# A change to a kernel

A Trainium2 kernel in Tile. Each change is traced through the code before it is run; then its result is given, and at the end why.

## The inputs

From the reference program:

~~~python
kernel_name = 'mk_seq_postln_d2_jaxref_r4_7ae0bc'
~~~

The reference program's inputs, by name, type and shape:

~~~text
L0_attn_x: float32 [2, 1024, 512]
L0_attn_cos: float32 [1024, 32]
L0_attn_sin: float32 [1024, 32]
L0_attn_Wq: float32 [512, 512]
L0_attn_Wk: float32 [512, 512]
L0_attn_Wv: float32 [512, 512]
L0_attn_Wo: float32 [512, 512]
L0_ffn_gate_up_packed: int32 [2816, 64]
L0_ffn_gate_up_scales: float16 [4, 2816]
L0_ffn_down_packed: int32 [512, 176]
L0_ffn_down_scales: float16 [11, 512]
L1_attn_Wq: float32 [32, 512]
L1_attn_Wk: float32 [32, 512]
L1_attn_Wog: float32 [512, 512]
L1_attn_Wig: float32 [512, 512]
L1_attn_Wo: float32 [512, 512]
L1_attn_g_norm_w: float32 [512]
L1_ffn_router_weight: float32 [512]
L1_ffn_router_bias: float32 [1]
L1_ffn_w1: float32 [512, 2048]
L1_ffn_b1: float32 [2048]
L1_ffn_w2: float32 [2048, 512]
L1_ffn_b2: float32 [512]
~~~

## The kernel

This version passes the check below. Parts that the changes do not touch are left out, as marked.

~~~python
import contextlib
from contextlib import ExitStack
import numpy as np
import concourse.bass as bass
import concourse.tile as tile
from concourse import mybir
from concourse._compat import with_exitstack
F32 = mybir.dt.float32
F32R = mybir.dt.float32r
F16 = mybir.dt.float16
BF16 = mybir.dt.bfloat16
I32 = mybir.dt.int32
# ... lines 13 to 15 left out
PSUM = bass.MemoryType.PSUM
DRAM = bass.MemoryType.DRAM
P = 128
B, T, C = 2, 1024, 512
NB = 4
KC = C // P
I_FF = 1408
NI = I_FF // P
DFF = 2048
NF = DFF // P
TOPK = 512
ROW = C + 4
CH = 64
# ... lines 29 to 34 stand in the diff
    same = (tt // CH) == (ii // CH)
    mid = (ii // CH) * CH + CH // 2 - 1
    e1 = np.where(same & (tt > mid) & (tt <= ii), 1.0, 0.0)
# ... lines 38 to 40 left out
    parts = {
        "ident": np.eye(P),
# ... lines 43 to 51 left out
    at, n = {}, 0
    for name, a in parts.items():
        at[name] = (n, a.shape[1])
# ... lines 55 to 58 left out
_TABLE, _AT, _SHIFT = _constants()
@with_exitstack
def body(ctx: ExitStack, tc: tile.TileContext, a: dict, out: bass.AP):
    nc = tc.nc
    cpool = ctx.enter_context(tc.tile_pool(name="const", bufs=1))
    xpool = ctx.enter_context(tc.tile_pool(name="x", bufs=1))
    xtp = ctx.enter_context(tc.tile_pool(name="xT", bufs=1))
    wpool = ctx.enter_context(tc.tile_pool(name="w", bufs=1))
    sp = ctx.enter_context(tc.tile_pool(name="small", bufs=3))
    psum = ctx.enter_context(tc.tile_pool(name="psum", bufs=1, space=PSUM))
    dram = ctx.enter_context(tc.tile_pool(name="dram", bufs=1, space=DRAM))
    rings, turn_of = {"mm": range(4), "acc": range(4, 8)}, {"mm": 0, "acc": 0, "sum": 0, "free": 0}
    def bank(ring, name):
        i = rings[ring][turn_of[ring] % len(rings[ring])]
        turn_of[ring] += 1
        return psum.tile([P, 512], F32, tag=f"bank{i}", name=name)
    def mm_bank(name):
        return bank("mm", name)
    def acc_bank(name):
        return bank("acc", name)
# ... lines 79 to 85 stand in the diff
    def const(name):
        at, n = _AT[name]
        return table[:, at : at + n]
    ident = const("ident")
    def place_w(i, name):
        return wpool.tile([P, KC, C], F32, tag=f"A{i}", name=name)
    Wq, Wk, Wv, Wo = (place_w(i, name) for i, name in enumerate(("Wq", "Wk", "Wv", "Wo")))
    x_row = [xpool.tile([P, 4, ROW], F32, tag=f"x{i}", name=f"x{i}") for i in range(NB)]
    x_t = [x[:, :, :C] for x in x_row]
    def load_w(dst, name):
        nc.sync.dma_start(out=dst, in_=a[name].rearrange("(k p) o -> p k o", p=P))
    def xT_slot(i, name, dtype=F32):
        return xtp.tile([P, KC, 512], dtype, tag=f"xT{i}", name=name)
# ... lines 99 to 110 left out
    for k in range(KC):
        for half in ((slice(0, 256), slice(256, 512)) if k == 0 else (slice(0, 512),)):
            nc.sync.dma_start(out=Wk[:, k, half], in_=a["WkT"][k * P : (k + 1) * P, half])
        for part in ((slice(0, 128), slice(128, 256), slice(256, 512)) if k == 0 else (slice(0, 512),)):
            (nc.sync if part.start == 256 else nc.scalar).dma_start(out=t[:, k, part], in_=src[:, k, part])
    xT = {0: t}
    load_x(0)
    xT[1] = load_xT(1)
    shift = cpool.tile([P, 1], I32, name="shift")
# ... lines 120 to 126 stand in the diff
        nc.gpsimd.tensor_copy(
            x_row[blk][:, :, C:], const("place")[:, 4 * blk : 4 * blk + 4].unsqueeze(2).to_broadcast([P, 4, ROW - C])
        )
    gw = cpool.tile([P, KC], F32, name="gw")
    b1 = cpool.tile([P, NF], F32, name="b1")
    rw = cpool.tile([P, C], F32, name="rw")
    b2 = cpool.tile([P, C], F32, name="b2")
    rb = cpool.tile([P, 1], F32, name="rb")
    wqk = cpool.tile([P, KC, 64], F32, name="wqk")
    def load_rest():
# ... lines 137 to 142 stand in the diff
        nc.sync.dma_start(out=wqk[:, :, 0:32], in_=a["W1qT"].rearrange("(k p) o -> p k o", p=P))
        nc.sync.dma_start(out=wqk[:, :, 32:64], in_=a["W1kT"].rearrange("(k p) o -> p k o", p=P))
    def layernorm(x, mv, eps=1e-5, by=nc.vector):
        n = x.shape[1]
        rs = sp.tile([P, 4], F32, tag="rs", name="rs")
        nc.vector.tensor_scalar_add(rs[:, :n], mv[:, :, 1], eps)
        power = nc.gpsimd.tensor_tensor(rs[:, :n], rs[:, :n], const("mhalf")[:, :n], ALU.pow).ins
        for i in range(n):
            by.tensor_scalar(x[:, i], x[:, i], mv[:, i, 0:1], rs[:, i : i + 1], ALU.subtract, ALU.mult)
        return power
    def row_stats(mv, x):
        st = sp.tile([P, 6], F32, tag="st", name="st")
        nc.vector.bn_stats(st, x)
        nc.vector.bn_aggr(mv, st)
    last_turned = [None]
    def transposed(x, name, room=mm_bank):
        pt = room(name)
        for k in range(KC):
            ins = nc.tensor.transpose(pt[:, k * P : (k + 1) * P], x[:, k * P : (k + 1) * P], ident).ins
        last_turned[0] = ins
        return pt
    def split_tiles(blk):
        i, j = ((2, 2), (1, 0), (0, 1), (2, 2))[blk]
        hi = xT_slot(i, "x1Th", F32R)
        lo = wpool.tile([P, KC, 512], F32R, tag=f"A{j}", name="x1Tl")
        return hi, lo
    def split_quarter(parts, blk, i, room=mm_bank):
        hi, lo = (t[:, :, i * P : (i + 1) * P] for t in parts)
        pt = transposed(x_t[blk][:, i], "x1Tp", room).rearrange("p (k t) -> p k t", k=KC)
        nc.scalar.copy(hi, pt)
        nc.vector.tensor_sub(lo, pt, hi.bitcast(F32))
    def project(ps, lhs, w, start=True, stop=True):
        for k in range(KC):
            nc.tensor.matmul(ps, lhs[:, k], w[:, k], start=start and k == 0, stop=stop and k == KC - 1)
# ... lines 177 to 203 stand in the diff
    def unpack_some(n):
        for _ in range(n):
            job = next(to_unpack, None)
# ... lines 207 to 212 stand in the diff
            e = e.rearrange("p (r c) -> p r c", r=2)
        nc.scalar.activation(e, ps, AF.Relu, scale=-1.0)
        last_elu[0] = nc.scalar.activation(e, e, AF.Exp, scale=-1.0).ins
        anchor[0] = nc.vector.scalar_tensor_tensor(dst, ps, 0.0, e, ALU.max, ALU.add).ins
    ones = wk.tile([P, P], F32, name="ones", bufs=1)
    nc.vector.memset(ones, 1.0)
    idle = bank("acc", "idle")
    for _ in range(8):
        ins = nc.tensor.matmul(idle[:, :P], ones, ones, start=True, stop=True).ins
# ... lines 222 to 224 left out
    def new_pair(name):
        return wk.tile([P, 2, C], F32, tag="kq", name=name, bufs=3)
    pieces_of = lambda t: t.rearrange("p (k c) -> p k c", k=2)
    def sums_of_weights(w, rooms):
        B11, B12, B21, B22 = (w[:, 2 * e : 2 * e + 2, 256 * o : 256 * o + 256] for e in range(2) for o in range(2))
        T1, T2, T4, T3 = (*rooms, B12)[:4]
        for dst, x, y in ((T1, B12, B11), (T2, B22, T1), (T4, B21, T2), (T3, B22, B12)):
            nc.vector.tensor_sub(dst, x, y)
        return T1, T2, T3, T4
    def by_seven(x, w, T, rooms, pairs, ready):
        A11, A12, A21, A22 = (x[:, 2 * e : 2 * e + 2, 256 * t : 256 * t + 256] for t in range(2) for e in range(2))
        B11, B12, B21, B22 = (w[:, 2 * e : 2 * e + 2, 256 * o : 256 * o + 256] for e in range(2) for o in range(2))
        T1, T2, T3, T4 = T
        S1, S2, S3 = rooms
        def product(ps, a, b, first):
            with behind():
                for r in range(2):
                    for k in range(2):
                        ins = nc.tensor.matmul(
                            ps[:, 256 * r : 256 * r + 256], a[:, k, r * P : (r + 1) * P], b[:, k],
                            start=first and r == 0 and k == 0, stop=k == 1, skip_group_check=True,
                        ).ins
            last_pe[0] = ins
            return ps.rearrange("p (r c) -> p r c", r=2)
# ... lines 249 to 252 left out
        c11, c12, c21, c22 = (pairs[t][:, :, 256 * o : 256 * o + 256] for t in range(2) for o in range(2))
# ... lines 254 to 257 left out
        p2 = product(mm_bank("P2"), A12, B21, True)
# ... lines 259 to 264 left out
        p7 = product(side, S3, T3, True)
# ... lines 266 to 280 left out
    slices = lambda t, at, to: [pieces_of(t[:, i]) for i in range(at, to)]
    pairs_of, mv_of, G_of, acc_of, ksum_of = {}, {}, {}, {}, {}
    tile_of = lambda i: slice(i * P, (i + 1) * P)
# ... lines 284 to 307 left out
    def spread_ksum(b):
        sp_ = mm_bank("ksumb")
        with behind():
            last_pe[0] = nc.tensor.matmul(sp_, ones, ksum_of[b], start=True, stop=True).ins
        nc.scalar.copy(ksum_of[b].rearrange("p (j c d) -> p c j d", j=4, c=4), by_heads(sp_))
    by_heads = lambda x: x.rearrange("p (c j d) -> p c j d", c=4, j=4)
# ... lines 314 to 320 stand in the diff
            e = wk.tile([P, C], F32, tag="e", name="qk")
            nc.vector.tensor_mul(e, x, ksum_of[blk // 2])
            z = sp.tile([P, 16], F32, tag="z", name="z", bufs=2)
            nc.vector.tensor_reduce(z, e.rearrange("p (h d) -> p h d", d=32), AX.X, ALU.add)
            nc.vector.tensor_scalar_add(z, z, 1e-6)
            nc.vector.reciprocal(z, z)
            x3 = x.rearrange("p (h d) -> p h d", d=32)
            weighed[0] = nc.vector.tensor_mul(x3, x3, z.unsqueeze(2).to_broadcast([P, 16, 32])).ins
    weighed = [None]
    vkm_of, qT, TG, o_of, parts = {}, {}, {}, {}, []
    def values(b):
        vk = mm_bank("vk")
        with behind():
            for c in range(KC):
                cut = slice(c * P, (c + 1) * P)
# ... lines 336 to 339 left out
        nc.scalar.copy(vkm_of[b], vk.rearrange("p (c d) -> p c d", c=KC))
    def G_rows(b):
        gp = [acc_bank("gp") for _ in range(4)]
        quad = lambda i: slice(32 * i, 32 * i + 32)
        for j in range(4):
            for c in range(KC):
                with behind():
                    last_pe[0] = nc.tensor.matmul(
                        gp[j][quad(c)], vkm_of[b][quad(j), c, quad(j)], Wo[quad(j), c], start=True, stop=True
# ... lines 349 to 362 stand in the diff
        nc.scalar.copy(qT[blk][:, :, tile_of(i)], pt.rearrange("p (k t) -> p k t", k=KC))
    def o_products(blk):
        A11, A12, A21, A22 = (qT[blk][:, 2 * e : 2 * e + 2, 256 * t : 256 * t + 256] for t in range(2) for e in range(2))
        G = G_of[blk // 2]
        B11, _, B21, B22 = (G[:, 2 * e : 2 * e + 2, 256 * o : 256 * o + 256] for e in range(2) for o in range(2))
        (T1, T2, T3, T4), S1 = TG[blk // 2]
        S2 = pieces_of(wk.tile([P, 512], F32, tag="qS", name="qS", bufs=1))
        def product(ps, a, b, first, t, o):
            with behind():
                for r in range(2):
                    for k in range(2):
                        ins = nc.tensor.matmul(
                            ps[:, 256 * r : 256 * r + 256], a[:, k, r * P : (r + 1) * P], b[:, k],
                            start=first and r == 0 and k == 0, stop=k == 1, skip_group_check=True,
                        ).ins
            last_pe[0] = ins
            x = x_t[blk][:, 2 * t : 2 * t + 2, 256 * o : 256 * o + 256]
            nc.vector.tensor_add(x, x, ps.rearrange("p (r c) -> p r c", r=2))
# ... lines 381 to 400 left out
        mv = mv_of[blk] = sp.tile([P, 4, 2], F32, tag="mv", name="mv")
# ... lines 402 to 416 left out
            mv_of[blk] = sp.tile([P, 4, 2], F32, tag="mv", name="mv")
# ... lines 418 to 428 left out
    first = [mm_bank("kp") for _ in range(4)]
# ... lines 430 to 438 left out
    rings.update(mm=(0, 1), sum=(2, 3))
    turn_of.update(mm=0)
    Ts = {"k": sums_of_weights(Wk, slices(Tk, 0, 3))}
# ... lines 442 to 449 left out
        for _ in products:
# ... lines 451 to 467 left out
    job = lambda n: [lambda: unpack_some(n)]
# ... lines 469 to 472 left out
    step = lambda f, *x: [lambda: f(*x)]
    def all_free():
        rings["free"] = rings["mm"]
    for b in range(B):
        i, j = 2 * b, 2 * b + 1
        if b:
            run(
                k_products(i),
                turns(1, 0, 1) + job(1), job(1),
                turns(1, 2, 3) + some_o(1, 1) + job(1), some_o(1, 2) + job(1), some_o(1, 5) + job(1),
            )
        q_ready = [] if b else step(q_weights)
        run(
            k_products(j), [],
# ... lines 487 to 497 stand in the diff
            q_products(i, lambda t: weigh(i, t)), [],
            some_xk(j, 0, 1) + job(1 + b), some_xk(j, 2) + step(spread_ksum, b) + job(1), some_xk(j, 3) + job(1 + b),
        )
        if b == 0:
            xT[2] = load_xT(2)
        split = [step(split_some, n) if b else [] for n in range(4)]
        rings["free"] = (rings["sum"][(turn_of["sum"] + 1) % 2],)
# ... lines 505 to 513 left out
        if b == 0:
            xT[3] = load_xT(3)
# ... lines 516 to 519 left out
    late = mv_of[3]
    unpack_some(1000)
    sg = wk.tile([KC * FG, P], F32, name="sg", bufs=1)
    nc.gpsimd.tensor_copy(sg, gus)
# ... lines 524 to 532 stand in the diff
        if 0 in part:
            xT[blk] = xT_tile("x2T")
        for i in part:
            pt = transposed(x_t[blk][:, i], "x2Tp")
            nc.scalar.copy(xT[blk][:, :, i * P : (i + 1) * P], pt.rearrange("p (k t) -> p k t", k=KC))
        return last_turned[0]
    def logits(b, room):
        lT = mm_bank("lT")
        for k in range(KC):
            for g in range(2):
                with tc.issue_after(last_turned[0]):
                    last_turned[0] = nc.tensor.matmul(
                        lT[64 * g : 64 * g + 64], wqk[:, k], xT[2 * b + g][:, k], start=k == 0, stop=k == KC - 1
                    ).ins
        nc.scalar.copy(room, lT)
        return room
    def turned_logits(lT):
        lp = mm_bank("lp")
        for i in range(4):
            last_turned[0] = nc.tensor.transpose(lp[:, i * P : (i + 1) * P], lT[:, i * P : (i + 1) * P], ident).ins
        return lp
    class Gates:
        def __init__(self, lp, rooms):
# ... lines 556 to 569 left out
            nc.vector.tensor_reduce(den, q, AX.X, ALU.add)
            nc.vector.reciprocal(den, den)
            nc.vector.tensor_mul(q, q, den.unsqueeze(2).to_broadcast([P, 8, 32]))
        def decayed(self, kd, e):
            ep = mm_bank("ep")
            ins = nc.tensor.matmul(
                ep[:, :256], const("suf"), self.l.rearrange("p i d -> p (i d)"), start=True, stop=True
            ).ins
            nc.scalar.activation(e.rearrange("p i d -> p (i d)"), ep[:, :256], AF.Exp)
# ... lines 579 to 687 stand in the diff
                rs = roots[blk] = sp.tile([P, 4], F32, tag="rs", name="rs")
                nc.vector.tensor_scalar_add(rs, mv[:, :, 1], 1e-5)
                nc.gpsimd.tensor_tensor(rs, rs, const("mhalf"), ALU.pow)
# ... lines 691 to 789 stand in the diff
            n = int(np.prod(shape))
            x = big[:, at : at + n]
            if len(shape) == 1:
                return x
            return x.rearrange(f"p ({' '.join(names)}) -> p {' '.join(names)}", **dict(zip(names, shape)))
        def part(i, shape, name=None):
            return shaped(2048 * i, shape)
        gsums = [part(i, [2, KC, 256]) for i in range(3)]
        W1oT = part(3, [4, 512])
        kd_room, o_room = shaped(8192, [8, 32]), shaped(9216, [KC, 512])
# ... lines 800 to 807 left out
        def sums_of_gate():
            nc.vector.tensor_add(gS1, gA21, gA22)
            nc.vector.tensor_sub(gS2, gS1, gA11)
            nc.vector.tensor_sub(gS3, gA11, gA21)
            nc.vector.tensor_sub(gS4, gA12, gS2)
# ... lines 813 to 845 stand in the diff
    load_w(W1o, "W1oT")
    nc.sync.dma_start(out=w1, in_=a["w1"].rearrange("(k p) f -> p k f", p=P))
    jk = ctx.enter_context(tc.tile_pool(name="jk", bufs=2))
    s3 = ctx.enter_context(ExitStack())
    wk = s3.enter_context(tc.tile_pool(name="s3", bufs=1))
    NJ = NF // 2
# ... lines 852 to 858 left out
    new_state = lambda: wk.tile([P, C], F32, tag="S", name="S", bufs=3)
# ... lines 860 to 869 left out
    def scores(blk, gates, beside=None):
        if blk not in fronts:
# ... lines 872 to 892 left out
        sc = mm_bank("sc")
# ... lines 894 to 897 left out
        A = wk.tile([P, 4, P], F32, tag="A3", name="A3")
# ... lines 899 to 901 left out
        b, tiles = blk // 2, range(3 if blk % 2 else 4)
# ... lines 903 to 905 left out
        up = mm_bank("up3")
# ... lines 907 to 942 left out
                sq = jk.tile([P, 512], F32, tag="junk", name="sq")
# ... lines 944 to 950 left out
        ms = inv[blk] = sp.tile([P, 4], F32, tag="ms3", name="ms3")
        nc.vector.tensor_scalar(ms, mp[:, :4], 1.0 / C, 1e-5, ALU.mult, ALU.add)
        nc.gpsimd.tensor_tensor(ms, ms, const("mhalf"), ALU.pow)
# ... lines 954 to 976 left out
        def end(e):
            half = u.rearrange("p (m e) t -> p m e t", e=2)[:, :, e]
            if e == 0:
                nc.scalar.activation(half, half, AF.Silu)
            for m in range(2):
                f = 2 * m + e
                ins = nc.vector.scalar_tensor_tensor(
                    u[:, f], oT[blk][:, f], gw[:, f : f + 1], u[:, f], ALU.mult, ALU.mult
                ).ins
            return ins
        one, two = acc_bank("go"), acc_bank("go")
        p1 = product(one, gA11, x, 0, True)
        yield
        p5 = product(two, gS1, gT1, 0, True)
# ... lines 991 to 995 left out
        c11, c12, c21, c22 = (c[:, :, e, s] for e in range(2) for s in range(2))
# ... lines 997 to 999 left out
        p2 = lambda: nc.vector.tensor_add(c11, c11, product(acc_bank("go"), gA12, oT[blk], 0, True)).ins
        p7 = lambda: nc.vector.tensor_add(c22, c22, product(one, gS3, x, 1, False)).ins
        p3 = lambda: product(two, gS4, oT[blk], 1, False)
# ... lines 1003 to 1020 left out
        B11, B12, B21, B22 = (W1o.rearrange("p (m e) (o c) -> p m e o c", e=2, o=2)[:, :, e, o] for e in range(2) for o in range(2))
        Ts = [W1oT[:, i].rearrange("p (m c) -> p m c", m=2) for i in range(4)]
        for dst, x, y in ((Ts[0], B12, B11), (Ts[1], B22, Ts[0]), (Ts[3], B21, Ts[1]), (Ts[2], B22, B12)):
            nc.vector.tensor_sub(dst, x, y)
        return (B11, B21, B22), Ts
    def sums_of_u():
        A = uT[0].rearrange("p (m e) (s t) -> p m e s t", e=2, s=2)
        A11, A12, A21, A22 = (A[:, :, e, s] for s in range(2) for e in range(2))
# ... lines 1029 to 1031 left out
        ins = nc.vector.tensor_sub(A21, A11, A21).ins
        return (A11, A12, A21, A22), (S1, S2), ins
    def finish_by_seven(blk, u, w):
        (A11, A12, A21, A22), (S1, S2) = u
        (B11, B21, B22), (T1, T2, T3, T4) = w
# ... lines 1037 to 1051 left out
        grow, p2, side = acc_bank("grow3"), mm_bank("P2"), mm_bank("P7")
# ... lines 1053 to 1065 left out
        steps = [(i, n) for i in range(4) for n in range(4)]
# ... lines 1067 to 1071 left out
        mv = sp.tile([P, 4, 2], F32, tag="mv", name="mv")
# ... lines 1073 to 1077 left out
    def scored_rows(blk, mv=None):
        if mv is None:
            mv = sp.tile([P, 4, 2], F32, tag="mv", name="mv")
# ... lines 1081 to 1085 left out
            junk = jk.tile([P, C], F32, tag="junk", name="junk")
# ... lines 1087 to 1105 left out
        cnt = sp.tile([P, 8, 3], F32, tag="cnt", name="cnt", bufs=1)
# ... lines 1107 to 1110 left out
            cmp = jk.tile([P, T], BF16, tag="junk", name="cmp")
# ... lines 1112 to 1126 left out
        rows = []
# ... lines 1128 to 1139 left out
        mv = sp.tile([P, 4, 2], F32, tag="mv", name="mv")
# ... lines 1141 to 1144 left out
    def fetch(b, room=None):
        xs = xT_tile("xs")
        room = room or xT_tile("xsT")
# ... lines 1148 to 1153 left out
        T = room.rearrange("p (i k) (h t) -> p i k h t", k=2, h=2)
        T1, T2, T3, T4 = (T[:, i // 2, :, i % 2] for i in range(4))
        B11, B12, B21, B22 = x[:, :2, :256], x[:, :2, 256:], x[:, 2:, :256], x[:, 2:, 256:]
# ... lines 1157 to 1166 left out
        (B11, B21, B22), (T1, T2, T3, T4) = xs
# ... lines 1168 to 1170 left out
        def product(w, g, x):
            ps = either_bank("hp")
            with tc.issue_after(last_hp[0]) if last_hp[0] else contextlib.nullcontext():
                for j in range(2):
                    for k in range(2):
                        ins = nc.tensor.matmul(
                            ps[:, 256 * j : 256 * j + 256], w[:, k, 2 * g + j], x[:, k], start=k == 0, stop=k == 1
                        ).ins
            last_hp[0] = ins
            return ps.rearrange("p (j t) -> p j t", j=2)
# ... lines 1181 to 1207 left out
        room = w34.tile([P, 4, NJ, 256], F32, tag="w1", name="w2sums")
        T1, T2, T4 = (room[:, i] for i in range(3))
# ... lines 1210 to 1242 left out
        def add(ps, x, w, r):
            for j in range(NJ):
                nc.tensor.matmul(
                    ps[:, 256 * r : 256 * r + 256], x(r, j), w(j), start=j == 0, stop=j == NJ - 1
                )
        def product(x, w):
            ps = either_bank("yp")
            for r in range(2):
                add(ps, x, w, r)
            return ps
# ... lines 1253 to 1270 left out
                    junk = jk.tile([P, C], F32, tag="junk", name="junk")
# ... lines 1272 to 1280 left out
            stats = sp.tile([P, 8, 6], F32, tag="stats", name="stats", bufs=2)
            parts = {}
            def to_x(i, half, y, n=256):
                k = parts[i] = parts.get(i, -1) + 1
                at = 256 * half
                if n < 256:
                    at += 128 * (k - 1)
                x = xs[:, i, at : at + n]
                nc.vector.scalar_tensor_tensor(x, y, weight[:, i : i + 1], x, ALU.mult, ALU.add)
                nc.vector.bn_stats(stats[:, 2 * i + k], x)
# ... lines 1291 to 1368 left out
        now.squares(range(4), jk.tile([P, C], F32, tag="junk", name="junk"))
# ... lines 1370 to 1372 left out
    for blk in range(NB):
# ... lines 1374 to 1382 left out
                lT = logits(1, jk.tile([P, 512], F32, tag="junk", name="lT"))
# ... lines 1384 to 1400 left out
                            last_3[0] = gates.decayed(kd_room, jk.tile([P, 8, 32], F32, tag="junk", name="e3"))
# ... lines 1402 to 1451 left out
    _, xs = fetch(0)
# ... lines 1453 to 1456 left out
    wk = ctx.enter_context(tc.tile_pool(name="s4", bufs=2))
# ... lines 1458 to 1461 left out
    room = xT_tile("row")
# ... lines 1463 to 1465 left out
    later = []
    def rank_some(n):
        for _ in range(n):
# ... lines 1469 to 1473 left out
        later[1] = sums_of_x(later[1], x_room(0, "xsums"))
# ... lines 1475 to 1484 left out
    def get(name):
        return np.asarray(inputs[name])
# ... lines 1487 to 1525 left out
~~~

## The check

Each version is built for the chip and then run in the instruction-level simulator with its race detector on. The run must end, and the outputs must be finite and agree with the reference within bounds. A version can fail by a data race, a semaphore race, a deadlock, NaN or inf, wrong values, a read of memory that it has not written, or a refusal by the build. The simulator fills memory that was never written with NaN and refuses most reads of bytes that still belong to an earlier tile. Tile gives a tile its slot at its first write; tiles of one tag take their slots in the order in which the code first writes them, while other ready work may be reordered; a deadlock over slots is found when the kernel is built.

## Change 1, to the kernel above

~~~diff
--- before.py
+++ after.py
@@ -29,6 +29,7 @@
 FG = 2 * NI
 CODE = -(1 << 31) + 0x0E000000
 UNIT = 2.0**14
+TINY = 2.0**-60
 def _constants():
     t = np.arange(P)
     tt, ii = t[:, None], t[None, :]
@@ -79,7 +80,16 @@
     fp4 = ctx.enter_context(ExitStack())
     wfp4 = fp4.enter_context(tc.tile_pool(name="wfp4", bufs=1))
     wgu = wpool.tile([P, KC, 2 * I_FF], F32R, tag="big", name="wgu")
-    wdn = wfp4.tile([P, NI, C], F32, name="wdn")
+    wdn, wdn_parts = {}, (0, 3, 7, NI)
+    staged = [
+        wfp4.tile([P, to - at, C], F32, tag=f"wdn{i}", name=f"staged{i}")
+        for i, (at, to) in enumerate(zip(wdn_parts, wdn_parts[1:]))
+    ]
+    def wdn_group(g):
+        i = sum(g >= at for at in wdn_parts[1:])
+        if i not in wdn:
+            wdn[i] = wfp4.tile([P, wdn_parts[i + 1] - wdn_parts[i], C], F32R, tag=f"wdn{i}", name=f"wdn{i}")
+        return wdn[i][:, g - wdn_parts[i]]
     gus = wfp4.tile([KC * FG, P], F16, name="gus")
     scale = wfp4.tile([P, KC * FG], F32, name="scale")
     table = cpool.tile([P, _TABLE.shape[1]], F32, name="table")
@@ -120,7 +130,7 @@
     nc.sync.dma_start(out=shift, in_=a["shift"])
     nc.sync.dma_start(out=table, in_=a["table"])
     load_x(1)
-    load_w(wdn[:, 3:7], "WqT")
+    load_w(staged[1], "WqT")
     load_w(Wv, "WvT")
     load_w(Wo, "WoT")
     for blk in range(NB):
@@ -137,6 +147,7 @@
         load_x(2)
         load_x(3)
         nc.sync.dma_start(out=gus, in_=a["gus"].rearrange("k (f p) -> (k f) p", p=P))
+        ratios_of_down()
         nc.sync.dma_start(out=gw, in_=a["gw"])
         nc.sync.dma_start(out=b1, in_=a["b1"])
         nc.sync.dma_start(out=rb, in_=a["rb"].to_broadcast([P, 1]))
@@ -177,27 +188,22 @@
     s1 = ctx.enter_context(ExitStack())
     wk = s1.enter_context(tc.tile_pool(name="s1", bufs=2))
     dq = s1.enter_context(tc.tile_pool(name="dq", bufs=2))
-    def unpack(dst, packed, scales, n):
+    def unpack(dst, packed, n):
         pk = dq.tile([P, 704], I32, tag="pk", name="pk")[:, :n]
         src = bass.AP(packed.tensor, packed.offset, [packed.ap[0], (0, 8), packed.ap[1]])
         nc.sync.dma_start(out=pk, in_=src)
         nc.vector.tensor_scalar(pk, pk, shift, 3, ALU.logical_shift_left, ALU.arith_shift_right)
         nc.vector.tensor_scalar(pk, pk, CODE, None, ALU.bitwise_and)
         half = pk.bitcast(F16).rearrange("p (n two) -> p n two", two=2)[:, :, 1]
-        if scales is None:
-            nc.scalar.activation(dst, half, AF.Copy, scale=UNIT)
-        else:
-            sc = dq.tile([P, C], F16, tag="sc", name="sc")[:, :n]
-            nc.sync.dma_start(out=sc, in_=scales.to_broadcast([P, n]))
-            nc.vector.scalar_tensor_tensor(dst, half, UNIT, sc, ALU.mult, ALU.mult)
+        nc.scalar.activation(dst, half, AF.Copy, scale=UNIT)
     def unpacking():
         n = 704
         for j in range(2 * I_FF // n):
             cut = slice(j * n, (j + 1) * n)
             for g in range(KC):
-                yield wgu[:, g, cut], a["gu"][16 * g : 16 * (g + 1), cut], None, n
+                yield wgu[:, g, cut], a["gu"][16 * g : 16 * (g + 1), cut], n
         for g in (*range(3, NI), *range(3)):
-            yield wdn[:, g], a["dn"][16 * g : 16 * (g + 1), :], a["dns"][g : g + 1, :], C
+            yield wdn_group(g), a["dn"][16 * g : 16 * (g + 1), :], C
     to_unpack = unpacking()
     last_elu = [None]
     anchor = [None]
@@ -207,6 +213,24 @@
             if job is not None:
                 with tc.issue_after(anchor[0]):
                     unpack(*job)
+    steps_of_dn = dram.tile([NI, C], F32, name="steps")
+    def nonzero(x, room):
+        nc.vector.tensor_scalar(room, x, 0.0, TINY, ALU.is_equal, ALU.mult)
+        nc.vector.tensor_add(room, room, x)
+    def ratios_of_down():
+        n = 4 * (NI - 1)
+        rows = a["dns"].rearrange("g (c p) -> (g c) p", p=P)
+        raw = wk.tile([n, 2, P], F16, name="dn_raw", bufs=1)
+        for i in range(2):
+            nc.sync.dma_start(out=raw[:, i], in_=rows[4 * i : 4 * i + n])
+        s = wk.tile([n, 2, P], F32, name="dn_scale", bufs=1)
+        r = wk.tile([n, P], F32, name="dn_ratio", bufs=1)
+        nonzero(raw, s)
+        nc.vector.reciprocal(r, s[:, 1])
+        nc.vector.tensor_mul(r, r, s[:, 0])
+        to = steps_of_dn.rearrange("g (c p) -> (g c) p", p=P)
+        nc.sync.dma_start(out=to[:n], in_=r)
+        nc.sync.dma_start(out=to[n:], in_=s[n - 4 :, 1])
     def elu1(dst, ps):
         e = wk.tile([P, C], F32, tag="e", name="e")
         if len(ps.shape) == 3:
@@ -314,7 +338,7 @@
     def q_weights():
         for k in range(KC):
             with tc.issue_after(last_elu[0]):
-                nc.scalar.copy(Wq[:, k].rearrange("p (j c d) -> p c j d", j=4, c=4), by_heads(wdn[:, 3 + k]))
+                nc.scalar.copy(Wq[:, k].rearrange("p (j c d) -> p c j d", j=4, c=4), by_heads(staged[1][:, k]))
     def weigh(blk, t):
         for r in range(2):
             x = pairs_of["q", blk][t][:, r]
@@ -349,14 +373,14 @@
                     ).ins
         for c in range(KC):
             nc.scalar.copy(G_of[b][:, c], gp[c])
-        room = wdn[:, 7:11] if b == 0 else place_w(3, "TG")
+        room = staged[2] if b == 0 else place_w(3, "TG")
         rooms = slices(room, 0, 3)
         if b:
             rooms.append(pieces_of(wk.tile([P, 512], F32, tag="qT3", name="T3", bufs=1)))
         TG[b] = sums_of_weights(G_of[b], rooms), pieces_of(room[:, 3])
     def turned(blk, i):
         if i == 0:
-            qT[blk] = wdn[:, 3:7] if blk < 2 else xT_slot(blk % 2, "qT")
+            qT[blk] = staged[1] if blk < 2 else xT_slot(blk % 2, "qT")
         with behind():
             pt = transposed(pairs_of["q", blk][i // 2][:, i % 2], "qTp", acc_bank)
         last_pe[0] = last_turned[0]
@@ -487,11 +511,11 @@
             some_xk(i, 0, 1) + job(2), some_xk(i, 2) + job(1) + q_ready, some_xk(i, 3) + job(1), job(1 + b),
         )
         if b == 0:
-            Ts["q"] = sums_of_weights(Wq, slices(wdn, 0, 3))
+            Ts["q"] = sums_of_weights(Wq, slices(staged[0], 0, 3))
         else:
             Tq = place_w(1, "Tq")
             for n in range(3):
-                nc.scalar.copy(Tq[:, n], wdn[:, n])
+                nc.scalar.copy(Tq[:, n], staged[0][:, n])
             Ts["q"] = (*slices(Tq, 0, 2), Ts["q"][2], *slices(Tq, 2, 3))
             S_rooms[0] = pieces_of(Tq[:, 3])
         run(
@@ -524,9 +548,14 @@
     pg = mm_bank("pg")
     nc.tensor.transpose(pg[:, : KC * FG], sg, ident[: KC * FG, : KC * FG])
     nc.scalar.copy(scale, pg[:, : KC * FG])
+    spare_scale = wk.tile([P, KC * FG], F32, name="gu_scale", bufs=1)
+    nonzero(scale, spare_scale)
+    nc.vector.tensor_copy(scale, spare_scale)
+    nc.vector.reciprocal(spare_scale[:, FG:], scale[:, FG:])
+    nc.vector.tensor_mul(scale[:, : (KC - 1) * FG], scale[:, : (KC - 1) * FG], spare_scale[:, FG:])
     nc.scalar.activation(sp.tile([P, 16], F32, tag="z", name="first", bufs=2)[:, :1], ident[:, :1], AF.Silu)
     s1.close()
-    free = iter([1, 2, 0] * 4)
+    free = iter([1, 0, 2] * 4)
     def xT_tile(name):
         return xT_slot(next(free), name)
     def turn(blk, part=range(4)):
@@ -579,109 +608,92 @@
             self.kd = kd
             nc.vector.tensor_mul(kd, e, self.k)
             return ins
+    ACT, DVE, POOL = mybir.EngineType.Activation, mybir.EngineType.DVE, mybir.EngineType.Pool
     with tc.tile_pool(name="s2", bufs=1) as wk2:
-        NP = (NI - 1) // 2
-        rooms = [[wk2.tile([P, 512], F32, name=f"{n}{i}") for n in ("gate", "up")] for i in range(2)]
-        spare, junk = b2, rw
-        extra = [wk2.tile([P, 3, 512], F32, name="h_even")]
-        T1, T2, T4 = (wk2.tile([P, NP, 256], F32, name=f"T{i}") for i in (1, 2, 4))
-        S = wk2.tile([P, NP, 2, P], F32, name="S")
-        rooms.append([T4.rearrange("p j c -> p (j c)")[:, i * 512 : (i + 1) * 512] for i in range(2)])
-        extra.append(wk2.tile([P, 3, 512], F32, name="h_odd"))
-        halves = wdn[:, : 2 * NP].rearrange("p (j e) (o c) -> p j e o c", e=2, o=2)
-        B11, B12, B21, B22 = (halves[:, :, e, o] for e in range(2) for o in range(2))
-        def sums_of_wdn():
-            for dst, x, y in ((T1, B12, B11), (T2, B22, T1), (T4, B21, T2), (B12, B22, B12)):
-                for j in (slice(0, 3), slice(3, NP)):
-                    yield nc.gpsimd.tensor_sub(dst[:, j], x[:, j], y[:, j])
-        def scaled_sums(f, parts, gate, up, by_three, beside=None):
-            ins = None
-            for k in range(KC):
-                for acc, at, name in ((gate, f, "gatep"), (up, NI + f, "upp")):
-                    ps = mm_bank(name)
-                    with ExitStack() if ins is None else tc.issue_after(ins):
-                        for x in parts:
-                            ins = nc.tensor.matmul(
-                                ps, wgu[:, k, at * P : (at + 1) * P], x[:, k], start=x is parts[0], stop=x is parts[1]
-                            ).ins
-                    s = scale[:, k * FG + at : k * FG + at + 1]
-                    if k == 0:
-                        nc.scalar.activation(acc, ps, AF.Copy, scale=s)
-                    elif k == KC - 1 and acc is up and by_three:
-                        third = (spare, junk)[f % 2]
-                        nc.scalar.activation(third, ps, AF.Copy, scale=s)
-                        nc.gpsimd.tensor_add(acc, acc, third)
+        junk = rw
+        ratio = wk2.tile([P, NI, C], F32, name="ratio")
+        for g in range(NI):
+            nc.sync.dma_start(out=ratio[:, g], in_=steps_of_dn[g : g + 1, :].to_broadcast([P, C]))
+        silu = wk2.tile([P, 512], F32, name="silu")
+        whole = wk2.tile([P, 512], F32, name="whole")
+        halves = [[wk2.tile([P, 512], F32R, name=f"h{n}{i}") for n in ("hi", "lo")] for i in range(3)]
+        last = turn_of["acc"]
+        y_banks = [4 + (last + i) % 4 for i in (2, 3, 0, 1)]
+        chunk_banks = [(2, 3), (0, 1), tuple(y_banks[2:])]
+        def bank_tile(i, name):
+            return psum.tile([P, 512], F32, tag=f"bank{i}", name=name)
+        def in_two(ps, pairs, start, stop):
+            for n, (w, x) in enumerate(pairs):
+                nc.tensor.matmul(
+                    ps, w, x, start=start and n == 0, stop=stop and n == 1, skip_group_check=True
+                )
+        parts_of = {0: parts}
+        class Chunk:
+            def __init__(self, n, banks):
+                self.n, self.f, self.parts = n, n % NI, parts_of[n // NI]
+                self.ps = [bank_tile(i, name) for i, name in zip(banks, ("gatep", "upp"))]
+            def product(self, e, k):
+                at = e * NI + self.f
+                w = wgu[:, k, at * P : (at + 1) * P]
+                in_two(self.ps[e], [(w, x[:, k]) for x in self.parts], k == 0, k == KC - 1)
+            def end(self, e, k, by):
+                at = k * FG + e * NI + self.f
+                s, ps = scale[:, at : at + 1], self.ps[e]
+                if k < KC - 1:
+                    if by is ACT:
+                        nc.scalar.activation(ps, ps, AF.Copy, scale=s)
                     else:
-                        last = nc.vector.scalar_tensor_tensor(acc, ps, s, acc, ALU.mult, ALU.add).ins
-                with tc.issue_after(ins):
-                    ins = beside(k) or ins
-            return ins, last
-        class Hidden:
+                        nc.vector.tensor_scalar(ps, ps, s, None, ALU.mult)
+                elif e == 0:
+                    nc.scalar.activation(silu, ps, AF.Silu, scale=s)
+                else:
+                    nc.vector.scalar_tensor_tensor(whole, ps, s, silu, ALU.mult, ALU.mult)
+                    hi, lo = halves[self.n % 3]
+                    nc.gpsimd.tensor_copy(hi, whole)
+                    nc.gpsimd.tensor_sub(lo, whole, hi.bitcast(F32))
+            def step(self, e, k, by):
+                self.product(e, k)
+                self.end(e, k, by)
+        class Normed:
             def __init__(self, blk):
-                i, j = ((0, 1), (2, 2), (1, 0), (0, 1))[blk]
-                self.rooms = xT_slot(i, "h"), place_w(j, "h"), extra[blk % 2]
-            def chunk(self, f):
-                return self.rooms[f // 4][:, f % 4]
-            def block(self, e, s):
-                return lambda j: self.chunk(2 * j + e).rearrange("p (r s t) -> p r s t", s=2, t=P)[:, :, s]
-            def last(self, s):
-                return self.block(0, s)(NP)
-        of_S = lambda j: S[:, j]
-        last_p = [None]
-        def down(h, y_of):
-            A11, A12, A21, A22 = (h.block(e, s) for s in range(2) for e in range(2))
-            def whole(name, x, w, tail=None):
-                ps = acc_bank(name)
-                for r in range(2):
-                    cut = ps[:, 256 * r : 256 * r + 256]
-                    for j in range(NP):
-                        yield
-                        last_p[0] = nc.tensor.matmul(
-                            cut, x(j)[:, r], w[:, j], start=j == 0, stop=j == NP - 1 and tail is None
-                        ).ins
-                    if tail is not None:
-                        yield
-                        last_p[0] = of_last(cut, r, *tail, start=False)
-                return ps.rearrange("p (r c) -> p r c", r=2)
-            def of_last(cut, r, s, o, start):
-                return nc.tensor.matmul(
-                    cut, h.last(s)[:, r], wdn[:, NI - 1, 256 * o : 256 * o + 256], start=start, stop=True
-                ).ins
-            def sums(op, dst, x, y):
-                for j in range(NP):
-                    ins = nc.gpsimd.tensor_tensor(dst(j), x(j), y(j), op).ins
-                return ins
-            sums(ALU.add, of_S, A21, A22)
-            p1 = yield from whole("P1", A11, B11)
-            c11, c12, c21, c22 = y_of()
-            nc.scalar.copy(c21, p1)
-            p2 = yield from whole("P2", A12, B21, (0, 0))
-            nc.vector.tensor_add(c11, c21, p2)
-            p5 = yield from whole("P5", of_S, T1)
-            nc.vector.tensor_add(c12, c21, p5)
-            ins = sums(ALU.subtract, of_S, of_S, A11)
-            with tc.issue_after(ins):
-                ins = sums(ALU.subtract, A21, A11, A21)
-            with tc.issue_after(ins):
-                sums(ALU.subtract, A12, A12, of_S)
-            p4 = yield from whole("P4", A22, T4, (1, 0))
-            nc.vector.tensor_add(c21, c21, p4)
-            p6 = yield from whole("P6", of_S, T2)
-            nc.vector.tensor_add(c12, c12, p6)
-            nc.vector.tensor_add(c21, c21, p6)
-            p7 = yield from whole("P7", A21, B12)
-            nc.vector.tensor_add(c22, c12, p7)
-            nc.vector.tensor_add(c21, c21, p7)
-            p3 = yield from whole("P3", A12, B22, (0, 1))
-            nc.vector.tensor_add(c12, c12, p3)
-            p8 = acc_bank("P8")
-            for r in range(2):
+                self.blk = blk
+                self.ms = sp.tile([P, 4], F32, tag="ms", name="ms")
+                self.mv = sp.tile([P, 4, 2], F32, tag="mv", name="mv")
+                self.ps = {}
+            def product(self, i, g):
+                if g == 0:
+                    self.ps[i] = bank_tile(y_banks[i], "yp")
+                ps = self.ps[i]
+                in_two(
+                    ps, [(x[:, tile_of(i)], wdn_group(g)) for x in halves[(self.blk * NI + g) % 3]], g == 0, g == NI - 1
+                )
+                if g == NI - 1 and i == 0:
+                    self.y = place_w(3, "y")
+                nc.vector.tensor_tensor(self.y[:, i] if g == NI - 1 else ps, ps, ratio[:, g], ALU.mult)
+            def squares(self, part, junk=junk):
+                for i in part:
+                    nc.scalar.activation(junk, self.y[:, i], AF.Square, accum_out=self.ms[:, i : i + 1])
+            def power(self):
+                ms = self.ms
+                nc.gpsimd.tensor_scalar(ms, ms, 1.0 / C, 1e-6, ALU.mult, ALU.add)
+                nc.gpsimd.tensor_tensor(ms, ms, const("mhalf"), ALU.pow)
+            def to_x(self, part):
+                for i in part:
+                    x = x_t[self.blk][:, i]
+                    nc.scalar.activation(self.y[:, i], self.y[:, i], AF.Copy, scale=self.ms[:, i : i + 1])
+                    nc.gpsimd.tensor_add(x, x, self.y[:, i])
+            def stats(self, i):
+                row_stats(self.mv[:, i], x_t[self.blk][:, i])
+            def norm(self):
+                norm_tiles(self.blk, self.mv, range(4))
+            def rest(self):
+                for i in range(4):
+                    x = x_t[self.blk][:, i]
+                    nc.vector.scalar_tensor_tensor(x, self.y[:, i], self.ms[:, i : i + 1], x, ALU.mult, ALU.add)
                 yield
-                last_p[0] = of_last(p8[:, 256 * r : 256 * r + 256], r, 1, 1, start=True)
-            nc.vector.tensor_add(c22, c22, p8.rearrange("p (r c) -> p r c", r=2))
-        def take(pieces, n):
-            for _ in range(n):
-                next(pieces, None)
+                for i in range(4):
+                    row_stats(self.mv[:, i], x_t[self.blk][:, i])
+                layernorm(x_t[self.blk], self.mv)
         roots = {}
         def norm_tiles(blk, mv, part):
             if blk not in roots:
@@ -691,99 +703,102 @@
             for i in part:
                 x = x_t[blk][:, i]
                 nc.gpsimd.tensor_scalar(x, x, mv[:, i, 0:1], roots[blk][:, i : i + 1], ALU.subtract, ALU.mult)
-        class Normed:
-            def __init__(self, blk):
-                self.blk = blk
-                self.ms = sp.tile([P, 4], F32, tag="ms", name="ms")
-                self.mv = sp.tile([P, 4, 2], F32, tag="mv", name="mv")
-            def room(self):
-                self.y = place_w(3, "y")
-                y = self.y.rearrange("p (r s) (o c) -> p s o r c", s=2, o=2)
-                return [y[:, s, o] for s in range(2) for o in range(2)]
-            def squares(self, part, junk=junk):
-                for i in part:
-                    nc.scalar.activation(junk, self.y[:, i], AF.Square, accum_out=self.ms[:, i : i + 1])
-            def power(self):
-                ms = self.ms
-                nc.gpsimd.tensor_scalar(ms, ms, 1.0 / C, 1e-6, ALU.mult, ALU.add)
-                return nc.gpsimd.tensor_tensor(ms, ms, const("mhalf"), ALU.pow).ins
-            def scaled(self):
-                for i in range(4):
-                    nc.scalar.activation(self.y[:, i], self.y[:, i], AF.Copy, scale=self.ms[:, i : i + 1])
-            def to_x(self, part):
-                for i in part:
-                    x = x_t[self.blk][:, i]
-                    nc.gpsimd.tensor_add(x, x, self.y[:, i])
-            def stats(self):
-                for i in range(4):
-                    row_stats(self.mv[:, i], x_t[self.blk][:, i])
-            def norm(self, part):
-                norm_tiles(self.blk, self.mv, part)
-            def steps(self):
-                return {
-                    0: lambda: (self.squares(range(4)), self.power()),
-                    1: lambda: (self.scaled(), self.to_x(range(4))),
-                    4: self.stats,
-                    7: lambda: self.norm(range(4)),
-                }
-            def rest(self):
-                for i in range(4):
-                    x = x_t[self.blk][:, i]
-                    nc.vector.scalar_tensor_tensor(x, self.y[:, i], self.ms[:, i : i + 1], x, ALU.mult, ALU.add)
-                yield
-                for i in range(4):
-                    row_stats(self.mv[:, i], x_t[self.blk][:, i])
-                layernorm(x_t[self.blk], self.mv)
-        rings["acc"] = [4 + (turn_of["acc"] + i) % 4 for i in (2, 3)]
-        rings["mm"] = [i for i in range(8) if i not in rings["acc"]]
-        wsums = sums_of_wdn()
-        now, pieces = None, iter(())
-        for blk in range(NB):
-            h = Hidden(blk)
-            for f in range(NI):
-                if f == 0 and blk:
-                    with tc.issue_after(hm):
-                        take(pieces, 1)
-                gate, up = rooms[f % 3 if blk == 0 else (f + blk - 1) % 2]
-                if f == 8:
-                    if blk < NB - 1:
-                        coming = split_tiles(blk + 1)
-                    else:
-                        Wig = place_w(0, "Wig")
-                        load_w(Wig, "WigT")
-                def quarter(k):
-                    if k % 2 and f in (8, 9):
-                        i = 2 * (f - 8) + k // 2
-                        if blk < NB - 1:
-                            split_quarter(coming, blk + 1, i)
-                        else:
-                            turn(0, (i,))
-                        return last_turned[0]
-                by_three = f % 2 == 1 or f >= 8 if blk == 0 else f >= 8 and blk < NB - 1
-                with tc.issue_after(mm) if blk or f else ExitStack():
-                    mm, st = scaled_sums(f, parts, gate, up, by_three, quarter)
-                sl = nc.scalar.activation(gate, gate, AF.Silu).ins
-                hm = nc.gpsimd.tensor_mul(h.chunk(f), up, gate).ins
-                with tc.issue_after(mm), tc.issue_after(st), tc.issue_after(hm), tc.issue_after(sl):
-                    if blk == 0 and f in (0, 2, 4, 6):
-                        norm_tiles(3, late, (f // 2,))
-                    for _ in range((1, 5, 1, 1)[f] if blk == 1 and f < 4 else 0):
-                        next(wsums)
-                    if blk > 1 and f in old_steps:
-                        old_steps[f]()
-                    if blk and f in (1, 4, 7):
-                        take(pieces, {1: 22, 4: 32, 7: 24}[f])
-                        mm = last_p[0]
-                    if blk == NB - 1 and f == 9:
-                        now.squares(range(4))
-                        now.power()
-            parts = coming
-            old, now = now, Normed(blk)
-            pieces = down(h, now.room)
-            if blk > 0:
-                old_steps = old.steps()
-        Wog = place_w(2, "Wog")
-        load_w(Wog, "WogT")
+        normed, coming = {}, {}
+        def y_pair(m, half):
+            blk, g = divmod(m, NI)
+            if blk not in normed:
+                normed[blk] = Normed(blk)
+            for i in (2 * half, 2 * half + 1):
+                normed[blk].product(i, g)
+        def x2_tile(blk, i, name_bank):
+            if i == 0:
+                xT[blk] = xT_tile("x2T")
+            pt = transposed(x_t[blk][:, i], "x2Tp", name_bank)
+            nc.scalar.copy(xT[blk][:, :, tile_of(i)], pt.rearrange("p (k t) -> p k t", k=KC))
+        def split(blk, i, name_bank):
+            if i == 0:
+                parts_of[blk] = split_tiles(blk)
+            split_quarter(parts_of[blk], blk, i, name_bank)
+        turned_in, later = {}, {}
+        for blk in range(NB - 1):
+            first = 4 if blk == 0 else NI * blk + 6
+            for i in range(4):
+                turned_in[first + i] = lambda room, blk=blk, i=i: split(blk + 1, i, room)
+        for n, (blk, i) in {32: (0, 0), 33: (0, 1), 34: (0, 2), 35: (0, 3), 39: (1, 0), 40: (1, 1), 41: (1, 2), 42: (1, 3)}.items():
+            turned_in[n] = lambda room, blk=blk, i=i: x2_tile(blk, i, room)
+        def add(n, half, job):
+            later.setdefault((n, half), []).append(job)
+        for b in range(NB - 1):
+            n = NI * (b + 1)
+            of = lambda f, b=b: lambda: f(normed[b])
+            add(n + 2, 1, of(lambda y: y.squares((0, 1))))
+            add(n + 3, 0, of(lambda y: (y.squares((2, 3)), y.power())))
+            add(n + 3, 1, of(lambda y: y.to_x((0,))))
+            add(n + 4, 0, of(lambda y: y.to_x((1,))))
+            add(n + 4, 1, of(lambda y: y.to_x((2,))))
+            add(n + 5, 0, of(lambda y: y.to_x((3,))))
+            for i in range(4):
+                add(n + 5 + (i + 1) // 2, (i + 1) % 2, of(lambda y, i=i: y.stats(i)))
+            add(n + 7, 1, of(lambda y: y.norm()))
+        for i in range(4):
+            add(3 + i, 1, lambda i=i: norm_tiles(3, late, (i,)))
+        def load_gate():
+            gate_w["Wig"] = place_w(0, "Wig")
+            load_w(gate_w["Wig"], "WigT")
+        def load_other_gate():
+            gate_w["Wog"] = place_w(1, "Wog")
+            load_w(gate_w["Wog"], "WogT")
+        gate_w = {}
+        add(25, 1, load_gate)
+        add(36, 1, load_other_gate)
+        LAST = NB * NI
+        with tc.manual_schedule(engines={mybir.EngineType.PE, ACT, DVE, POOL}):
+            chunks = {n: Chunk(n, chunk_banks[n]) for n in range(3)}
+            for k in range(KC):
+                for n in range(3):
+                    chunks[n].step(0, k, ACT)
+                    chunks[n].step(1, k, DVE)
+            taken = False
+            for n in range(3, LAST + 1):
+                if n < LAST:
+                    chunks[n] = Chunk(n, chunk_banks[n % 2])
+                new, old = chunks.get(n), chunks.get(n - 1) if n > 3 else None
+                for half in range(2):
+                    if old:
+                        old.step(0, 2 + half, ACT)
+                    if new and not (taken and half == 0):
+                        new.step(0, half, ACT)
+                    if old:
+                        old.step(1, 2 + half, DVE)
+                    if new:
+                        new.step(1, half, ACT)
+                    if new and taken and half == 0:
+                        new.step(0, half, ACT)
+                    for m, part in {(3, 0): ((0, 0), (0, 1)), (3, 1): ((1, 0),)}.get(
+                        (n, half), ((n - 2, 0),) if half else ((n - 3, 1),)
+                    ):
+                        y_pair(m, part)
+                    if n == LAST and half == 0:
+                        pl = bank_tile(chunk_banks[1 - n % 2][0], "lT")
+                        for k in range(KC):
+                            for g in range(2):
+                                nc.tensor.matmul(
+                                    pl[64 * g : 64 * g + 64], wqk[:, k], xT[g][:, k], start=k == 0, stop=k == KC - 1
+                                )
+                        nc.scalar.copy(b2, pl)
+                    taken = half == 1 and n in turned_in
+                    if taken:
+                        turned_in[n](lambda name: bank_tile(chunk_banks[(n - 1) % 2][0], name))
+                    for job in later.get((n, half), ()):
+                        job()
+            y_pair(LAST - 2, 1)
+            lp = bank_tile(chunk_banks[1 - LAST % 2][1], "lp")
+            for i in range(4):
+                last_turned[0] = nc.tensor.transpose(lp[:, tile_of(i)], b2[:, tile_of(i)], ident).ins
+            y_pair(LAST - 1, 0)
+            y_pair(LAST - 1, 1)
+        now = normed[NB - 1]
+        Wig, Wog = gate_w["Wig"], gate_w["Wog"]
         big = wpool.tile([P, 4 * 2048 + 3072], F32, tag="big", name="big")
         def shaped(at, shape):
             names = "abc"[: len(shape)]
@@ -813,33 +828,15 @@
         def x_sum(blk):
             nc.vector.tensor_sub(gT1, xT[blk][:, :, 256:], xT[blk][:, :, :256])
         rings["mm"], rings["acc"] = range(4), range(4, 8)
-        with tc.issue_after(st):
-            for _ in old.rest():
-                pass
-        for n, steps in enumerate((11, 12, 10, 12, 10, 10, 14)):
-            with tc.issue_after(mm), tc.issue_after(hm):
-                take(pieces, 3)
-            if n == 3:
-                with tc.issue_after(last_p[0]):
-                    lp = turned_logits(lT)
-                gate_rooms = [
-                    x[:, i * 256 : (i + 1) * 256].rearrange("p (i d) -> p i d", d=32) for x in (b2, rw) for i in range(2)
-                ]
-                gates = Gates(lp, gate_rooms[:3])
-            with tc.issue_after(mm), tc.issue_after(hm), tc.issue_after(last_turned[0]):
-                take(pieces, steps - 3)
-            if n < 2:
-                turn(1, (2 * n, 2 * n + 1))
-            if n == 2:
-                lT = logits(0, rooms[1][0])
-            if n == 3:
-                sums_of_gate()
-            if n == 4:
-                with tc.issue_after(last_p[0]):
-                    gates.decayed(kd_room, gate_rooms[3])
-                x_sum(0)
+        gate_rooms = [
+            x[:, i * 256 : (i + 1) * 256].rearrange("p (i d) -> p i d", d=32) for x in (b2, rw) for i in range(2)
+        ]
+        gates = Gates(lp, gate_rooms[:3])
+        sums_of_gate()
+        gates.decayed(kd_room, gate_rooms[3])
+        x_sum(0)
         ending = now.rest()
-        W1o = place_w(1, "W1o")
+        W1o = place_w(2, "W1o")
     fp4.close()
     w34 = ctx.enter_context(tc.tile_pool(name="w34", bufs=1))
     w1 = w34.tile([P, KC, DFF], F32, name="w1")
~~~

### Trace

1. Hunks in order.
 - `TINY` constant added.
 - `wdn` becomes three staged F32 tiles (3, 4, 4 groups; tags wdn0..2, pool bufs=1) plus lazily made F32R tiles on the same tags.
 - `load_w(staged[1], "WqT")`.
 - `load_rest` calls `ratios_of_down()` after the `gus` load.
 - `unpack` loses scales; `dn` is unpacked as code×UNIT into `wdn_group(g)`.
 - `nonzero` and `ratios_of_down` are new: DRAM tile `steps`, s1 tiles of 40 partitions.
 - `q_weights`, TG, qT and Tq are renamed to staged tiles.
 - `scale` becomes ratios between consecutive k.
 - `free` order becomes 1, 0, 2.
 - The s2 block is rewritten: in-place rescaling of PSUM between accumulating matmuls, a manual schedule over PE, ACT, DVE, POOL.
 - The tail: `gates`, W1o in A2.

2. Algebra of the scales. With s_k per group, `ps` starts as p0; `end` multiplies by s_0/s_1, p1 is added, then s_1/s_2, and the last multiply is by s_3. This gives Σ p_k s_k. In the setup, `spare_scale[:, FG:]` is 1/scale[FG:], and `scale[:, :(KC-1)*FG]` is multiplied by `spare_scale[:, FG:]`, 3·FG columns each with FG=22. Unscaled last block stays. Right. For down: `rows` is (11·4, 128); raw[:,0]=rows 0..39, raw[:,1]=rows 4..43, ratio = s_g/s_{g+1}; `to[:40]` gets it; `to[40:]` gets s[36:,1], which is rows 40..43. Right.

3. Zero handling: `nonzero` yields TINY where x is 0, since is_equal gives 1.0 times TINY, then adds x. Ratio s/TINY may be 2^60·s, finite in fp32; the product by TINY restores. With a zero scale in a middle group, earlier sums are multiplied by s/2^-60 and later by 2^-60/s', consistent; the zero group's own codes contribute codes×2^-60. Finite.

4. Operand check of `nonzero(raw, s)`: raw F16 [40,2,128], room F32; VectorE converts inputs. `s[n - 4 :, 1]` starts at partition 36, but it is read by a DMA, which may start anywhere. `r` and `s` start at partition 0. Compute is legal.

5. Space and life of wk names in s1: `dn_raw` 512 B, `dn_scale` 1 KiB, `dn_ratio` 512 B, gu_scale 88·4=352 B; the `sc` tag gave back 2×1 KiB. Growth is about 0.3 KiB. `gu_scale` is allocated before `s1.close()`. Growth is small; no sum is formed.

6. Is `steps_of_dn` defined before `load_rest` is called? `load_rest` is only defined before; `wk` is made in s1 afterwards, and the call site stands in left-out lines. The callee must be defined at that time; both `ratios_of_down` and `steps_of_dn` come right after `unpack_some`, and first calls to `run` come later. The call line is not shown. The rest of `load_rest` reads nothing of these. Closed as far as printed.

7. Slot order on the tags wdn0..2. Staged tile 1 is first written by the WqT load. Staged 0 is first written by `sums_of_weights(Wq, slices(staged[0], 0, 3))` at b=0; staged 2 at `TG` b=0. The unpack order is g 3..10, then 0..2: groups 3..6 replace staged[1], last used as qT for blk<2; groups 7..10 replace staged[2], used by TG[0]; groups 0..2 replace staged[0], whose last read is the Tq copies at b=1. Does any unpack come before those uses? Jobs: gu has 2816/704=4 cuts × 4 groups = 16 jobs, then dn. In b=0, printed jobs are 2+1+1+(1+b) ..., partly left out: with the printed line of k_products(j) 2+1+1+1 = 5, q_products 1+1+1 = 3, so 8 in the visible lines at b=0, plus left-out ones. The first dn job is the 17th. qT[1] is `staged[1]` for blk 1, whose o_products may run in b=1 (`some_o(1, 5)`) after one to three jobs. In the old kernel the same `wdn[:, 3:7]` bytes were shared in the same order: unpack of g=3 had to trail the o products that read its part of qT by program order, else the values would have been wrong. Here the first unpack's write to the new tile would wait for the release of the staged tile, after its accessors. The order of the statements is unchanged from the kernel whose data needed it: an unpack of group 3 before the last read of that part of qT would have overwritten it there. The same holds for the Tq copies of `wdn[:, n]` and groups 0..2. So by data necessity each staged access precedes the unpack of its own group, and likely the first unpack into its tile.

8. Could it deadlock on slots? The granularity is coarser: the first write of wdn1 (g=3) needs all staged[1] readers done. Before, group 3 only waited on the overlapping part of qT. `wdn_group` is called when the generator yields, on `next`, and the first write follows at once in `unpack`, with the issue_after anchor being an earlier instruction. All waited readers stand earlier in the code. No cycle.

9. F32R rules: `wdn` F32R is written by ACT activation with F32R output; `halves` hi by gpsimd tensor_copy F32R; lo by gpsimd tensor_sub F32R. The matmul in `in_two` takes lhsT hi F32R and rhs F32R; both agree. Codes are exact small values. `wgu` w and split x are F32R. `hi.bitcast(F32)` as in `split_quarter`. GpSimd operands are SBUF: whole, hi, lo. Good.

10. PSUM accumulation with in-place rescale. `start=True` for k=0,n=0 sets the bits on the bank; ACT writes to `ps` leave the bits; the next matmul, start False, accumulates onto the ACT-written data where the bit is set. The Trainium skill's PSUM page states exactly that: accumulation onto engine-written data where a matmul set the bit. `stop=stop and n == 1`: only the last. `skip_group_check=True` covers reading an open group. The product `nc.vector.tensor_tensor(... ps, ps, ratio[:, g])` has one PSUM input. The multiply with `whole` has ps and silu, one PSUM input. FP32 outputs. Legal.

11. Banks. `y_banks` are a permutation of 4..7. `chunk_banks` = (2,3),(0,1),(y_banks[2], y_banks[3]). Chunk 2 uses the third pair; y tiles 2, 3 of block 0 start at `y_pair(0, 1)`. At n=3, half 0: y_pair m=0, half 0 → y tiles 0,1; then (0,1) → tiles 2,3 whose banks hold chunk 2. Chunk 2's ends finished in the prologue loop, k=3. Tile releases follow. Good. Both chunk 0..2 are complete in the prologue; at n=3 `old` is None because n>3 is false. Chunk 3 uses chunk_banks[1]=(0,1), which was chunk 1; done. n=4: chunk_banks[0].

12. Steps at n: old does k=2,3; new does k=0,1. Chunk 3: k=0,1 at n=3, k=2,3 at n=4. Last: n=44, new None, old=chunk 43. Good. `halves[n%3]`: chunk n is written during n+1 half 1 (e=1,k=3). y_pair at (n, half 1) is m=n-2, half 0; at half 0 is (n-3, 1). So chunk m=n-2 was ended at iteration n-1, half 1: y read at n half 1 and at n+1 half 0. Its buffer m%3 is rewritten by chunk m+3, ended at m+4 = n+2. No overlap. Start: (3,0): m=0 both; (3,1): m=1 half 0; (4,0): m=1 half 1; (4,1): m=2 half 0. At n=44: half 0 (41,1), half 1 (42,0), then (42,1), (43,0), (43,1). All covered.

13. Manual schedule on PE: program order means that PE waits. Each `product(e, k+1)` on PE waits for the `end(e,k)` by ACT/DVE on the same bank. ACT and DVE in program order; all dependences point backward in code, so with every engine in code order no cycle. Slots: `bank_tile` at n=3 is first written after previous release; the users precede. In turned_in, the bank is `chunk_banks[(n-1)%2][0]`: after half 1 of n, old chunk n-1 is complete there. The tile for x2Tp/x1Tp takes bank of the e=0 of that pair; the next chunk n+1 uses chunk_banks[(n+1)%2], same pair; its e=0 step at half 0 is delayed by `taken`. `Chunk(n+1)` tile is made after. Good.

14. split order: split(blk+1) at NI·blk+6 .. +9, blk 0 at 4..7; parts of the next block needed at Chunk(11), n=11. blk 1: 17..20, needed at 22. Slots: `split_tiles` blk 1 takes xT slot 1 and A0; blk 2: xT0 and A1; blk 3: xT2, A2. Blk 0 was xT2, A2, released after chunk 10. Blk 3 split at n=28..31; fine. Wig in A0 at n=25: blk 1's lo in A0 last used by chunk 21, ended n=22. Wog in A1 at 36: blk 2 lo last used at chunk 32, n=33. x2T takes free order: 1, then 0: at n=32, xT1 (blk 1 hi) is free since n=22. At n=39, xT0 (blk 2 hi) free since n=33. W1o takes A2 after chunk 43. y in A3: place_w each block; TG[1]'s room A3 is earlier. At b, y of block 1 written at m=21, n=23/24; y of block 0 read until n=16. Good.

15. Is the x data ready? split(1) at n=4 reads x_t[1], already layernormed in the earlier phase, as before. x2_tile(0) at n=32 reads x_t[0] after `norm` at n=11+7=18. Block 1: norm at 29, used at 39. Block 2's at 40. `later` order: y of block 0 complete when m=10: half 0 at n=12, half 1 at (13, 0). squares (0,1) at (13,1); at `y_pair(10,1)` n=13 half 0 done. Fine. `normed[b]` exists.

16. `junk=rw` is written by squares; `rw` and `b2` loads: b2 is written with `nc.scalar.copy(b2, pl)`. rw and b2 were `spare, junk` before. Loaded later. `gate_rooms` use b2 and rw after lp transposes; with [P,256] halves. Gates(lp, gate_rooms[:3]) writes b2, ordered by Tile after the transposes read b2. The manual schedule ends before. now.rest() for block 3 needs `ms`: are `squares` and `power` called for block 3?

17. `add` runs for b in range(NB-1), 0..2. `normed[3]` gets y at `y_pair(43,·)`. After it, `now = normed[NB - 1]`, `ending = now.rest()`, and `rest()` multiplies by `self.ms`. The old code had `if blk == NB - 1 and f == 9: now.squares(range(4)); now.power()`, but with `now` then the block 2. For block 3 the left-out line 1291ff prints `now.squares(range(4), jk.tile(...))`, which takes `junk` as the second argument. `Normed.squares(part, junk=junk)` matches. So the later unchanged code computes it.

18. The old block 2's `old.rest()` is replaced by the `later` jobs at n=33+..40: 33+7=40. Good.

19. Names used later: `lT`, `turn`, `logits`, `turned_logits`. `logits(1, ...)` uses `last_turned[0]`, set in the lp transposes and again in `turn`. `last_p` uses in the left-out lines cannot be seen. `steps` is reassigned. `later` and `first` shadow earlier ones; `first` was the list used earlier; closures? `first = [mm_bank("kp")...]` is used before. `parts` is read in `parts_of`. `parts` is set for block 0 by `split_some`, unseen. `step` and `add` are not clobbered at that point. `halves` and `whole` are lists/tiles only here. `last = turn_of["acc"]`: fine.

20. s2 space: ratio 11·2 KiB=22 KiB, silu, whole 4 KiB, halves 12 KiB: 38 KiB. Old: rooms 8, extra 12, T 3×5=15, S 5 KiB: 40 KiB. It shrinks.

21. `gates`, `turned_in` lT room: at n=44 half 0, `chunk_banks[1 - 44%2][0]` = chunk_banks[1][0]; old chunk 43 uses chunk_banks[43%2]=chunk_banks[1]. Chunk 43's e=0 final step at half 1 (k=3) is still due on that bank! Its e=0: half 0 k=2, half 1 k=3. `pl` tile takes that tag at half 0, first written by the matmul before chunk 43's k=3 access. Check parity: `Chunk(n, chunk_banks[n % 2])`, 43 → chunk_banks[1] = (0,1). 1 - n%2 with n=44: n%2=0, so index 1. So pl claims bank 0 while chunk 43's gate tile is live there.

22. Recheck LAST: NB·NI = 4·11 = 44. I_FF 1408/128=11. So n=44, and the bank index is 1 → (0,1). Recheck half timing: for half 0 at n=44, `old.step(0, 2, ACT)`, `old.step(1, 2, DVE)`, y_pair, then pl. half 1: `old.step(0, 3, ACT)`: matmul into chunk 43's ps[0] on bank 0. Recheck step 11's prologue: `chunk_banks[n]` for n<3: irrelevant to 43. The collision stands unless 0 index: `1 - n % 2` is `1 - (n % 2)` = 1.

23. Consequence: pl needs the slot bank0 (bufs=1), whose release of "gatep" depends on all its accessors, including the k=3 matmul and Silu, written later. PE is in manual order: pl's matmul precedes the k=3 matmul on the PE. The release waits for instructions behind pl on the same queue: a cycle. Is step 13 to be corrected? It claimed all dependences point backward; this one points forward.

24. Remaining: `lp` takes chunk_banks[1][1] after the loop, when chunk 43 is done; fine.

25. Weighing. The slot cycle on bank 0 at n=44, half 0, is certain on every schedule that keeps PE in code order. It would be met when the build schedules the block, as a deadlock over slots; if the slot were instead handed over, a stale-tile access would follow. The forecast is a deadlock found at build.

Verdict before the run: it deadlocks (chance of passing: 8 in 100).

### Result

The version deadlocked.

~~~text
DeadlockException: Deadlock detected!
Tile cnt_4805 (needed by I-4806, InstMemset from kernel.py::1104) is waiting for a slot of tag 'cnt' (without tag= or offset=, a tile's tag is its name) of pool 'small' (bufs=1); all of that tag's slots are held by cnt_4359.
Tile w20_4747 (needed by I-4751, InstDMACopy from kernel.py::1458) is waiting for a slot of tag 'A0' of pool 'w' (bufs=1); all of that tag's slots are held by Wig_2608.
Tile W1o_3561 (needed by I-3568, InstDMACopy from kernel.py::106) is waiting for a slot of tag 'A2' of pool 'w' (bufs=1); all of that tag's slots are held by x1Tl_2743.
Tile w21_4748 (needed by I-4752, InstDMACopy from kernel.py::1458) is waiting for a slot of tag 'A1' of pool 'w' (bufs=1); all of that tag's slots are held by Wog_3145.
Tile big_3538 (needed by I-3552, InstTensorTensor from kernel.py::824) is waiting for a slot of tag 'big' (without tag= or offset=, a tile's tag is its name) of pool 'w' (bufs=1); all of that tag's slots are held by wgu_78.
Tile go_3616 (needed by I-3618, InstMatmult from kernel.py::964) is waiting for a slot of tag 'bank6' of pool 'psum' (bufs=1); all of that tag's slots are held by yp_3111.
Tile lT_3489 (needed by I-3490, InstMatmult from kernel.py::785) is waiting for a slot of tag 'bank0' of pool 'psum' (bufs=1); all of that tag's slots are held by gatep_3437.
Tile x2T_3603 (needed by I-3637, InstTensorCopy from kernel.py::566) is waiting for a slot of tag 'xT2' of pool 'xT' (bufs=1); all of that tag's slots are held by x1Th_2742.
If the tiles on a line above must be live at the same time, raise bufs= for their tag or give some of them another tag.
  line 1519, in kernel: with tile.TileContext(nc) as tc:
~~~

## Trying a fix

Steps 21 to 23 found this fault: `lT_3489`, needed by `I-3490`, waits for `bank0`, held by `gatep_3437` of chunk 43. The repair must supply a bank with no unfinished user; `chunk_banks[n % 2][0]`, bank 2, was last used by chunk 42, which ended at n=43.

~~~diff
--- before.py
+++ after.py
@@ -780,5 +780,5 @@
                         y_pair(m, part)
                     if n == LAST and half == 0:
-                        pl = bank_tile(chunk_banks[1 - n % 2][0], "lT")
+                        pl = bank_tile(chunk_banks[n % 2][0], "lT")
                         for k in range(KC):
                             for g in range(2):
~~~

No key 43 or 44 stands in `turned_in`, so every accessor of bank 2 precedes the logits in code order, and `lT` gets its slot. `lp` takes bank 1 only after chunk 43 has ended. The other printed waits name later tiles and should clear behind it. No space is added. The remaining risk is a fault in the tail, through left-out readers of W1o, `xT` or the block 3 root, or wrong values that the deadlock hid. Chance of passing: 84 in 100.

The patched version passed the check.

The patched version passed, so the slot cycle is gone and the tail gave no wrong values; it was not run on a chip. The patch cures the fault for the check and gives up no printed part of the change. "every accessor of bank 2 precedes the logits" holds only for the tiles made before `lT`: `rings["mm"]` becomes `range(4)` afterwards, so later tiles use bank 2 too. Placing the logits after half 1's `old.step` calls would free bank 0 as well. The tail risk was a guess at left-out lines.

## Why change 1 failed

The rule is Tile's slot behaviour: one slot per bank tag, released after all accessors, while `manual_schedule` holds PE in code order. On PE, a new tile's first write may not stand ahead of the last PE access to the tile that holds its only slot. Before the change, each gate product was started and ended within one call of `scaled_sums`, and `logits(0, rooms[1][0])` came after the whole chunk loop, so no chunk's bank was still open.

On a chip. The build stops while the instructions are being ordered, so no program exists and nothing reaches a chip.

The trace in hindsight. The forecast was right. Steps 21 to 23 decided it. Step 13 is false: "all dependences point backward in code, so with every engine in code order no cycle"; step 23 corrects it. Steps 6, 7 and 19 rested partly on left-out lines (the `load_rest` call, the remaining jobs and o products, later names), and step 8 leans on step 7. Three details are also wrong, and the forecast does not rest on them. Step 7 puts `some_o(1, 5)` after one to three jobs, but four `job(1)` entries stand before it in that `run` call. Step 17 calls the `now.squares(range(4), jk.tile(...))` line left out, but it is printed. Step 19 says that `later` shadows an earlier name, but the printed `later = []` stands further down. The pass of the patched version shows no failure from those places in the simulator.

To carry over. When a manually ordered pipeline adds a one-off tile on a shared tag with no free slot, such as a PSUM bank, compute which slot it takes at that exact point, and check that the current holder has no access left that stands behind the new tile's first write in the same engine's order, or that waits on an instruction there.
